# A change to a kernel

A Trainium2 kernel in raw Bass. Each change is traced through the code before it is run; then its result is given, and at the end why.

## The inputs

From the reference program:

~~~python
kernel_name = 'mk_recurrent_d2_jaxref_r8_fd8f37'
~~~

The reference program's inputs, by name, type and shape:

~~~text
L0_attn_x: float32 [4, 512, 512]
L0_attn_wq: float32 [512, 512]
L0_attn_wk: float32 [512, 128]
L0_attn_wv: float32 [512, 128]
L0_attn_wo: float32 [512, 512]
L0_ffn_W_gate: float32 [512, 8]
L0_ffn_b_gate: float32 [8]
L0_ffn_W_e: float32 [8, 512, 512]
L0_ffn_b_e: float32 [8, 512]
L1_attn_Lambda_ri: float32 [64, 2]
L1_attn_p_ri: float32 [64, 2]
L1_attn_q_ri: float32 [64, 2]
L1_attn_Vc_ri: float32 [64, 64, 2]
L1_attn_Ct_ri: float32 [1, 64, 2]
L1_attn_Bp: float32 [64, 1]
L1_attn_D: float32 [1]
L1_attn_log_step: float32 [1]
L1_ffn_weight: float32 [512, 512]
L1_ffn_weight_scale_inv: float32 [4, 4]
L1_ffn_bias: float32 [512]
~~~

## The kernel

This version passes the check below. Parts that the changes do not touch are left out, as marked.

~~~python
from contextlib import ExitStack
import numpy as np
import concourse.bass as bass
from concourse import mybir
from concourse.alu_op_type import AluOpType as ALU
ACT = mybir.ActivationFunctionType
AX = mybir.AxisListType
F32 = mybir.dt.float32
BF16 = mybir.dt.bfloat16
U32 = mybir.dt.uint32
F32R = mybir.dt.float32r
I32 = mybir.dt.int32
P = 128
NB, S, D = 4, 512, 512
KB = D // P
TPB = S // P
NT = NB * TPB
H, HD, KV = 32, 16, 8
R = H // KV
E, TOPK = 8, 2
NS = 64
MT = NT * TOPK + E - 1
MPB = -(-MT // NB)
EPS = 1e-5
NEG = -1.0e30
VW = 32
KVG = 2 * KV * HD + E
NQK = KB + 1
HALF = R // 2
BLOCKS = [(j, t) for j in range(TPB) for t in range(j, TPB)]
PAIRED = [((0, 0), (0, 1)), ((0, 2), (0, 3)), ((2, 2), (2, 3)), ((1, 1), (3, 3)), ((1, 2), (1, 3))]
# ... lines 32 to 41 stand in the diff
    token_tile = 0
    for kind in PLAN:
        units.append((kind, tile if kind == "x" else token_tile))
        tile, token_tile = tile + (kind == "x"), token_tile + (kind == "o")
    assert tile == MT
    work, at = {}, 0
    for b in range(NB):
        for h, counts in enumerate(QUARTERS[b]):
            for gap, n in enumerate(counts):
                work[b, h, gap] = [(*divmod(q, KB),) for q in range(at, at + n)]
                at += n
    assert at == KB * len(units)
    return units, work
UNITS, WORK = schedule()
def times_of(k):
    return {UNITS[n][1]: GAPS * (b * KV + h) + gap for (b, h, gap), quarters in WORK.items() for n, q in quarters
            if q == k and UNITS[n][0] == "x"}
def ended(b, h, *gaps):
    return [UNITS[n] for gap in gaps for n, k in WORK[b, h, gap] if k == KB - 1]
# ... lines 61 to 69 stand in the diff
def rows_plan():
    gathered, stored, loaded = {}, {}, {}
# ... lines 72 to 77 stand in the diff
        stored.setdefault(divmod(q, 2), []).append(m)
        gathered.setdefault((q // 2, 0) if q > 1 and q % 2 else (max(q // 2 - 1, 0), 2), []).append(m)
    return gathered, stored, loaded
GATHERED, STORED, LOADED = rows_plan()
COLS = {}
_at = 0
for _name, _n in (("ident", P), ("half", 1), ("eps", 1), ("minus", 1), ("mask", S), ("tri", P), ("cos", TPB * 8), ("sin", TPB * 8), ("s4", 16),
                  ("lower", E * E), ("i128", NT), ("i128m", MT + 1), ("tile", MT), ("iota", P), ("tilenum", TOPK * NT), ("part", 1), ("sel", E), ("less", 1)):
    COLS[_name] = (_at, _at + _n)
    _at += _n
NCONST = _at
NFIRST = COLS["minus"][1]
def constants():
    c = np.zeros((P, NCONST), np.float32)
    def put(name, a):
        c[:, COLS[name][0]:COLS[name][1]] = np.asarray(a, np.float32).reshape(-1, COLS[name][1] - COLS[name][0])
    p = np.arange(P)
    put("ident", np.eye(P))
    put("mask", np.where(np.arange(S)[None, :] - (S - P) > p[:, None], NEG, 0.0))
    put("tri", p[:, None] < p[None, :])
    freq = (np.float32(1.0) / np.float32(10000.0) ** (np.arange(0, HD, 2, dtype=np.float32) / np.float32(HD))).astype(np.float32)
    angle = (np.arange(S, dtype=np.float32)[:, None] * freq[None, :]).astype(np.float32).astype(np.float64)
    put("cos", np.cos(angle).reshape(TPB, P, 8).transpose(1, 0, 2).reshape(P, -1))
    put("sin", np.sin(angle).reshape(TPB, P, 8).transpose(1, 0, 2).reshape(P, -1))
    theta = 2 * np.pi * np.arange(D) / D
    s4 = np.stack([1 - np.cos(theta), np.sin(theta), (1 + np.cos(theta)) / 2, -np.sin(theta) / 2])
    put("s4", s4.reshape(4, KB, P).transpose(2, 0, 1).reshape(P, -1))
    put("lower", (np.arange(E)[None, :] < np.arange(E)[:, None]).reshape(1, -1))
    put("i128", P * np.arange(NT)[None, :])
    put("tile", np.arange(MT)[None, :])
    put("i128m", P * np.arange(MT + 1)[None, :])
    put("iota", (p % KB * 32 + p // KB)[None, :])
    put("tilenum", np.arange(TOPK * NT)[None, :] % NT)
    put("part", p)
    put("half", -0.5)
    put("eps", EPS)
    put("minus", -1.0)
    put("less", -1.0 * (p // 8 % 8 == 1))
    put("sel", np.arange(E)[None, :] == p[:, None] % 32)
    ang = 2 * np.pi * ((np.arange(D)[:, None] * np.arange(D)[None, :]) % D) / D
    dft = np.stack([np.cos(ang), -np.sin(ang)]) / D
    return c, dft.astype(np.float32)
def due(n):
    return not isinstance(n, int) or n > 0
def nth(b, u):
    return b * (TPB // 2) + u // 2 + 1
def alone(e):
    e.nop(nofuse=True)
def aligned(address):
    return (address + 31) // 32 * 32
class Steps:
    def __init__(self):
        self.base, self.k, self.loop, self.per, self.start = 0, 0, None, 0, 0
    def one(self):
        self.k += 1
        return 1
    def count(self):
        n = self.base + self.k
        assert n > 0
        return n if self.loop is None else (self.loop - self.start) * self.per + n
    def enter(self, loop, per, start=1):
        self.close()
        self.loop, self.per, self.start = loop, per, start
    def leave(self, start, end):
        assert self.k == self.per, (self.k, self.per)
        self.base += self.per * (end - start)
        self.loop, self.k = None, 0
    def close(self):
        self.base += self.k
        self.k = 0
def build(nc, x_d, wq_d, wk_d, wv_d, wo_d, wg_d, bg_d, we_d, be_d, lam_d, p_d, q_d, vct_d, ct_d, bp_d, dd_d,
          step_d, wft_d, sc_d, bf_d, const_d, dft_d, out_d):
    ctx = ExitStack()
    with ctx:
        def sb(name, shape, dt=F32):
            return ctx.enter_context(nc.sbuf_tensor(name, shape, dt))
        def ps(name, shape, dt=F32):
            return ctx.enter_context(nc.psum_tensor(name, shape, dt))
        def sem(name):
            return ctx.enter_context(nc.semaphore(name))
# ... lines 158 to 191 left out
        slots = sb("slots", [P, TOPK, NT], U32)
# ... lines 193 to 287 left out
        first, second = picks[:, 0], picks[:, 1]
# ... lines 289 to 354 left out
        def dve_a(e, st):
# ... lines 356 to 360 left out
            def ranks(b, piece):
# ... lines 362 to 383 left out
                if piece == 3:
                    e.wait_ge(dve_steps, st.count())
                    f, s = first[:, of_all, :], second[:, of_all, :]
# ... lines 387 to 408 left out
            def rotate(b, u, name, last=None):
# ... lines 410 to 412 left out
                for i, table in enumerate(("cos", "sin")):
                    o4 = rt[:, u % 2, i, off:off + w].rearrange("p (h c d) -> p h c d", h=heads, c=2)
                    tab = const(table)[:, u * 8:u * 8 + 8].unsqueeze(1).unsqueeze(1)
                    if last is not None and i == 1:
                        e.wait_ge(dve_steps, st.count())
                        v.tensor_tensor(o4, x4, tab.to_broadcast([P, heads, 2, 8]), ALU.mult).then_inc(last, 1)
# ... lines 419 to 888 left out
        def dve_slots(e, st):
# ... lines 890 to 911 left out
            v.tensor_copy(slots[:, :, :], slot_f).then_inc(dve_steps, st.one())
            e.wait_ge(dve_steps, st.count())
            v.tensor_scalar(slot_r, slots[:, :, :], P - 1, None, ALU.bitwise_and).then_inc(dve_steps, st.one())
# ... lines 915 to 1062 left out
        def load_stack(e, b, h):
# ... lines 1064 to 1076 left out
            keys, queries, loaded = kt[:, h // 2 % 2, h % 2], qt[:, h // 2 % 2, h % 2], b_ld[h % 4]
            k_rows = qk_d[b][:, D + HD * h:D + HD * (h + 1), :]
            q_rows = qk_d[b][:, R * HD * h:R * HD * (h + 1), :].rearrange("c (s i r) t -> c s i (r t)", s=2, r=HALF)
            for s in range(2):
                for piece, (of_q, of_k) in enumerate(((0, 0), (0, 1), (1, 0))):
                    at = 64 * s + HD * piece
                    if b or h > 1:
                        e.dma_start(keys[at:at + HD].bitcast(F32), k_rows[of_k]).then_inc(loaded, 16)
                    e.dma_start(queries[at:at + HD].bitcast(F32).rearrange("i r t -> i (r t)"), q_rows[of_q, s]).then_inc(loaded, 16)
# ... lines 1086 to 1125 left out
            def next_gather(b, h, slot):
                for m in GATHERED.get((b * NG + h, slot), ()):
                    gather(m)
            values(0)
            for b in range(NB):
                go(b)
            st.close()
        QUERIES_OF = ((3,), (3,), (2, 0), (2, 0), (1, 1))
        LOWEST = -3.0e38
        def first_half(b, h, n):
            return (n + (b * NG + h < 2)) % 2, n // 2
        def turned_at(b, h):
            return bank[(0, 1)[h] if b * NG + h < 2 else 4][:, 0:P]
        def maxima(e, b, h, n):
            v = nc.vector
            s, kind = first_half(b, h, n)
            if n == 0 and due(at := nth_of(1, b, h, 0)):
                e.wait_ge(b_mx, at)
            e.wait_ge(b_s1, nth_of(NJ, b, h, n + 1))
            scores_in = s1_bank(b, h, n)
            at, heads = 0, (0, 1) if kind == 4 else (kind % 2,) * 2
            queries = QUERIES_OF[kind]
            for r, q in zip(heads, queries):
                w = P * (q + 1)
                part = scores_in[:, at:at + w]
                i = v.tensor_tensor_reduce(out=part, in0=part, in1=const("mask")[:, S - w:], scale=1.0, scalar=LOWEST, op0=ALU.add, op1=ALU.max,
                                           accum_out=row_max[:, HALF * s + r, q:q + 1])
                at += w
            i.then_inc(b_m, 1)
        def maxima_columns(e, b, h):
            e.wait_ge(b_m, nth_of(NJ, b, h, NJ))
            rows = row_max.rearrange("p (s r) t -> p s (r t)", s=2)
            nc.vector.tensor_copy(m_cols[:, :, 0:2], rows.unsqueeze(2).to_broadcast([P, 2, 2, HALF * TPB])).then_inc(b_mx, 1)
        def maxima_rows(e, st, b, h):
            v = nc.vector
            e.wait_ge(b_tm, nth_of(1, b, h, 1))
            if due(at := nth_of(32, b, h, 0)):
                e.wait_ge(b_mr, at)
            v.tensor_copy(m_high[:, :], turned_at(b, h)).then_inc(dve_steps, st.one())
            e.wait_ge(dve_steps, st.count())
            v.scalar_tensor_tensor(out=m_rows[:, :], in0=m_high[:, :].bitcast(F32), scalar=const("less"), in1=turned_at(b, h),
                                   op0=ALU.mult, op1=ALU.add).then_inc(b_me, 1)
        def dve_b(e, st):
            v = nc.vector
            def rows_of(b, h):
                e.wait_ge(b_pv, nth_of(4, b, h, 4))
                if due(at := nth_of(1, b, h, 0)):
                    e.wait_ge(b_on, at)
                v.transpose(oe.rearrange("p q c -> p (q c)"), bank[4]).then_inc(b_o, 1)
            def normalise(b, h):
                e.wait_ge(b_o, nth_of(1, b, h, 1))
                v.reciprocal(rsum, oe[:, :, HD]).then_inc(dve_steps, st.one())
                if h % 2 == 0 and due(at := b * PAIRS + h // 2):
                    e.wait_ge(b_o2, at)
                e.wait_ge(dve_steps, st.count())
                v.tensor_tensor(o2[:, :, h % 2 * HD:(h % 2 + 1) * HD], oe[:, :, 0:HD], rsum.unsqueeze(2).to_broadcast([P, QB, HD]), ALU.mult)\
                    .then_inc(b_on, 1)
            def pair_rows(b, i):
                e.wait_ge(b_on, nth_of(1, b, 2 * i, 2))
                if due(at := (b - 1 if i == 0 else b) * TPB):
                    e.wait_ge(b_p, at)
                v.transpose(ot[:, (b * PAIRS + i) % (PAIRS + 1)].rearrange("p t f -> p (t f)"), o2.rearrange("p q c -> p (q c)")).then_inc(b_o2, 1)
            def divided(b, h):
                normalise(b, h)
                if h % 2:
                    pair_rows(b, h // 2)
            def finish(b, h):
                rows_of(b, h)
                divided(b, h)
            def expert_x(m):
                e.wait_ge(m_xl[m % 2], 16 * (m // 2 + 1))
                if m > 1:
                    e.wait_ge(m_y, m - 1)
                v.transpose(xgt[:, m % 2].rearrange("p (c t r) -> p t c r", t=KB, c=KB), xg[m % 2].rearrange("p (t c k) -> p t c k", t=KB, c=KB))\
                    .then_inc(m_xt, 1)
            def go(b):
                for h in range(1 if b == 0 else 0, NG):
                    following = next_group(b, h, 1) if b * NG + h + 1 < NB * NG else None
                    after = next_group(b, h, 2) if b * NG + h + 2 < NB * NG else None
                    if following:
# ... lines 1206 to 1211 stand in the diff
                    if following:
                        for n in (7, 8, 9):
                            maxima(e, *following, n)
                        maxima_columns(e, *following)
                    if later:
                        normalise(*done)
                    if following:
                        maxima_rows(e, st, *following)
                    if later and done[1] % 2:
                        pair_rows(done[0], done[1] // 2)
                    for m in TURNS.get((b, h, 0), ()):
                        expert_x(m)
                    if after:
                        for n in (0, 1, 2):
                            maxima(e, *after, n)
                    if (b, h) == (NB - 1, NG - 1):
                        dve_tap_parts(e)
                        dve_scale(e)
                        dve_taps(e, st)
                        dve_scaled_high(e)
                        dve_scaled_low(e)
                        finish(b, h)
                        prepared(e, st, 0)
                    dve_s4(e, st, b, h)
                    if b == 0 and h in (2, 3):
                        numerators(e, st, h - 2)
                    for m in TURNS.get((b, h, 1), ()):
                        expert_x(m)
            for b in range(NB):
                go(b)
            st.close()
        def projected(e, b, u, from_bank=7):
            e.wait_ge(b_p, b * TPB + (u + 1))
            nc.scalar.copy(s_tok[:, b, u, :], bank[from_bank]).then_inc(b_s, 1)
        def exps(e, b, h, n):
            s, i = n % 2, n // 2
            e.wait_ge(b_s2, nth_of(NJ, b, h, n + 1))
            if due(at := nth_of(4, b, h, VALUES_OF[i] - 4)):
                e.wait_ge(b_pv, at)
            first, second = (BLOCKS.index(block) for block in PAIRED[i])
            nc.scalar.activation(pt[:, s, first:second + 1:second - first].rearrange("p c r q -> p c (r q)"),
                         s2_bank(b, h, n).rearrange("p (c x) -> p c x", c=2), ACT.Exp, scale=HD ** -0.5).then_inc(b_e, 1)
        def act_b(e):
            a = nc.scalar
            def expert_y(m):
                e.wait_ge(m_y, m + 1)
                if m > 1:
                    e.wait_ge(m_st[m % 2], 16 * (m // 2))
                a.activation(yo[:, m % 2, :], bank[7], ACT.Relu).then_inc(m_ye, 1)
            def results(b, h, *gaps):
                for kind, n in ended(b, h, *gaps):
                    if kind == "x":
                        expert_y(n)
                    else:
                        projected(e, n // TPB, n % TPB)
            def go(b):
                for h in range(1 if b == 0 else 0, NG):
                    following = next_group(b, h, 1) if b * NG + h + 1 < NB * NG else None
                    for n in (0, 1, 2, 3):
                        exps(e, b, h, n)
                    results(b, h, 0)
                    for n in (4, 5, 6):
                        exps(e, b, h, n)
                    early = len(WORK[b, h, 1]) > TURN_AFTER
                    if following and early:
                        maximum_rows(e, *following, 1)
                    results(b, h, 1)
                    exps(e, b, h, 7)
                    if following and not early:
                        maximum_rows(e, *following, 1)
                    for n in (8, 9):
                        exps(e, b, h, n)
                    results(b, h, 2, 3)
            for b in range(NB):
                go(b)
                if b == 0:
                    for half in range(2):
                        e.wait_ge(a_ps[half], 16 * NB)
            for u in range(2):
                gate(e, 0, u)
# ... lines 1292 to 1368 left out
        def pe_b(e):
# ... lines 1370 to 1372 left out
            def bank_free(n):
                if n > 0:
                    kind, done = UNITS[n - 1]
                    e.wait_ge(m_ye if kind == "x" else b_s, done + 1)
# ... lines 1377 to 1393 left out
                    e.wait_ge(b_wo, 16 * 2 * R)
                e.wait_ge(b_o2, b * PAIRS + k + 1)
                i = t.matmul(bank[to], ot[:, (b * PAIRS + k) % (PAIRS + 1), u, :], wo[:, k, :], start=(k == 0), stop=(k == KB - 1))
                if k == KB - 1:
                    i.then_inc(b_p, 1)
            def quarters(b, h, gap, first=0, end=None):
                for n, k in WORK[b, h, gap][first:end]:
                    kind, at = UNITS[n]
                    if k == 0:
                        bank_free(n)
                    if kind == "x":
                        expert(at, k)
                    else:
                        project(at // TPB, at % TPB, k)
            ex = {}
            def go(b):
                for h in range(1 if b == 0 else 0, NG if b < NB - 1 else NG - 1):
                    following = next_group(b, h, 1)
                    after = next_group(b, h, 2) if b * NG + h + 2 < NB * NG else None
                    scores(e, (3, 4, 5, 6), following, (0, 1, 2, 3), (b, h))
                    quarters(b, h, 0)
                    scores(e, (7, 8, 9), following, (4, 5, 6), (b, h))
                    quarters(b, h, 1, 0, TURN_AFTER)
                    turn_maxima(e, *following)
                    quarters(b, h, 1, TURN_AFTER)
                    scores(e, (0, 1, 2), after, (7, 8, 9), (b, h))
                    quarters(b, h, 2)
                    for j in ORDER:
                        values(e, b, h, j)
                    quarters(b, h, 3)
            def last_group(b, h):
                taken = (0, 0), (0, 1), (0, 2), (1, 0), (1, 1), (1, 2), (2, 0), (2, 1), (2, 2), (3, 0), (3, 1), (3, 2)
                def fill(first, end):
                    for u, k in taken[first:end]:
                        if (u, k) == (0, 0):
                            e.wait_ge(m_ye, MT)
                        if (u, k) == (1, 0):
                            e.wait_ge(b_me, NB * NG)
                        if (u, k) == (2, 0):
                            e.wait_ge(b_e, NB * NG * NJ)
                        project(b, u, k, PROJECT_BANK[u])
                e.wait_ge(b_m, NB * NG * NJ)
                fill(0, 2)
                scores(e, (), None, (0, 1, 2), (b, h))
                fill(2, 3)
                scores(e, (), None, (3, 4), (b, h))
                pe_taps(e, 0)
                scores(e, (), None, (5, 6, 7), (b, h))
                values(e, b, h, ORDER[0])
                fill(3, 4)
                scores(e, (), None, (8, 9), (b, h))
                pe_taps(e, 1)
                fill(4, 5)
                values(e, b, h, ORDER[1])
                fill(5, 6)
                values(e, b, h, ORDER[2])
                fill(6, 7)
                values(e, b, h, ORDER[3])
                fill(7, 12)
            for b in range(NB):
                go(b)
            last_group(NB - 1, NG - 1)
            return project
        def sp_b(e):
            def shuffles(b, h, place):
                for m in LOADED.get((b * NG + h, place), ()):
                    e.wait_ge(m_xs[m % 3], 16 * (m // 3 + 1))
                    if m > 1:
                        e.wait_ge(m_xt, m - 1)
                    if m == 1:
                        e.wait_ge(m_be, 9)
                    e.dma_start(xg[m % 2], x_rows[m]).then_inc(m_xl[m % 2], 16)
                for m in STORED.get((b * NG + h, place), ()):
                    e.wait_ge(m_x[m % 3], 16 * (m // 3 + 1))
                    e.dma_start(x_quarters[m], xr[m % 3].rearrange("p (c f) -> p c f", c=KB)).then_inc(m_xs[m % 3], 16)
            def stores(b, h, *gaps):
                for kind, m in ended(b, h, *gaps):
                    if kind == "x":
                        e.wait_ge(m_ye, m + 1)
                        e.dma_start(y_t[m], yo[:, m % 2, :]).then_inc(m_st[m % 2], 16)
# ... lines 1474 to 1479 stand in the diff
                    shuffles(b, h, 1)
                    if b * NG + h + 4 < NB * NG:
                        load_stack(e, *next_group(b, h, 4))
                    stores(b, h, 2, 3)
                    transform(b, h)
                    if (b, h) in STORES:
                        store_parts(e, NB - 1, STORES.index((b, h)))
                    if (b, h) in WEIGHTS:
                        out_weights(WEIGHTS.index((b, h)))
            STORES, WEIGHTS = [(0, 2), (0, 4)], [(0, 1), (0, 3), (0, 5), (0, 6)]
            TABLE = {1: (0,), 2: (1,), 3: (2,), 4: (3, 4), 5: (5, 6), 6: (7,)}
            def transform(b, h):
                for n in TABLE.get(h, ()) if b == NB - 1 else ():
                    if n == 0:
                        e.wait_ge(b_v, NB)
                        for half in range(2):
                            e.wait_ge(a_ps[half], 16 * NB)
                    c, k = divmod(n, KB)
                    if n == KB + 1:
                        for m in range(MT - 3, MT):
                            e.wait_ge(m_xs[m % 3], 16 * (m // 3 + 1))
                    e.dma_start(dft[c][:, k, :], dft_d[c, k * P:(k + 1) * P]).then_inc(c_dft, 16)
            def out_weights(r):
                for g in range(2):
                    at = VW * r + HD * g
                    e.dma_start(wo[at:at + HD], wo_d.rearrange("(k g r d) n -> g r d k n", g=2, r=R, d=HD)[g, r]).then_inc(b_wo, 16)
            for s in range(2):
                maximum_rows(e, 0, 0, s)
            for par in range(2):
                e.wait_ge(a_kvg[par], NT // 2)
            for x in (E - 2, E - 1):
                load_expert(e, x)
            for h in (2, 3):
                load_stack(e, 0, h)
            for b in range(NB):
                go(b)
        w_lin, c_x, c_g_o = w_e[:, 0], w_e[:, 1], w_e[:, 7]
        c_y = w_e[:, 2:4].rearrange("p e (t k) d -> p (e t) k d", k=TOPK)
        dft = [v_tok.rearrange("p b u n -> p (b u n)").rearrange("p (k n) -> p k n", k=KB), s_tok[:, NB - 1]]
        c_xn = w_e[:, 6, 0:2]
        c_g, c_o = c_g_o[:, 0:2], c_g_o[:, 2:4]
        c_xh = parts("c_xh", [P, 2, KB, P], "arena", 0)
        c_xl = parts("c_xl", [P, 2, KB, P], "arena", 2 * D)
        w_high = parts("w_high", [P, KB, D], "arena", OT_END)
        w_low = parts("w_low", [P, KB, D], "w_e", 0)
        toep_high = parts("toep_high", [P, D], "arena", OT_END + KB * D)
        toep_low = parts("toep_low", [P, D], "toep", 0)
        c_st = take([P, TPB, 8])
        c_mv = take([P, TPB, 2])
        c_rstd = take([P, TPB, 1])
        c_shift = take([P, TPB, 1])
        c_scale = take([P, KB, KB])
        c_bias = be_f
        taps = take([P, P + D], restart=2 * 2 * D)
        c_dft = sem("c_dft")
        c_w, c_ws, c_ts = sem("c_w"), sem("c_ws"), sem("c_ts")
        c_lo = sems("c_lo", 2)
        c_ld, c_ga = sems("c_ld", TPB), sems("c_ga", TPB)
        c_gate, c_x1, c_stat, c_root, c_r, c_n = (sems(n, 2) for n in ("c_gate", "c_x1", "c_stat", "c_root", "c_r", "c_n"))
        c_tr, c_te, c_lin, c_conv, c_pre, c_sil, c_prod, c_done = (
            sems(n, 2) for n in ("c_tr", "c_te", "c_lin", "c_conv", "c_pre", "c_sil", "c_prod", "c_done"))
        c_out = sems("c_out", TPB)
        def gate(e, b, u):
            e.wait_ge(c_ga[u], b * 32 + 32)
            nc.scalar.activation(c_y[:, u, 1, :], c_y[:, u, 0, :], ACT.Silu, scale=1.0 / TOPK).then_inc(c_gate[u % 2], 1)
        def sp_c(e):
            e.wait_ge(m_y, MT)
            e.dma_start(w_lin, wft_d.rearrange("(k p) n -> p k n", p=P)).then_inc(c_w, 16)
            e.dma_start(c_bias, bf_d.partition_broadcast(P)).then_inc(c_w, 16)
            e.dma_start(c_scale, sc_d.partition_broadcast(P)).then_inc(c_w, 16)
            for u in range(TPB):
                e.dma_start(c_x[:, u, :], x_t[u]).then_inc(c_ld[u], 16)
            sp_taps(e)
            def store(b, u):
                e.wait_ge(c_done[u % 2], nth(b, u))
                e.dma_start(out_t[b * TPB + u], c_o[:, u % 2, :]).then_inc(c_out[u], 16)
            def go(b, more):
                for u in range(TPB):
                    if more:
                        e.wait_ge(c_x1[u % 2], nth(b, u))
# ... lines 1560 to 1572 left out
        def rows(e, b, u):
# ... lines 1574 to 1583 left out
            e.indirect_dma_start(c_y[:, u, 0, :], None, y_d, bass.IndirectOffsetOnAxis(ap=slots[:, 0, n:n + 1], axis=0))\
             .then_inc(c_ga[u], 16)
        def more_rows(e, b, u):
# ... lines 1587 to 1589 left out
            e.indirect_dma_start(c_y[:, u, 0, :], None, y_d, bass.IndirectOffsetOnAxis(ap=slots[:, 1, n:n + 1], axis=0),
# ... lines 1591 to 1862 left out
~~~

## The check

Each version is built for the chip and then run in the instruction-level simulator with its race detector on. The run must end, and the outputs must be finite and agree with the reference within bounds. A version can fail by a data race, a semaphore race, a deadlock, NaN or inf, wrong values, a read of memory that it has not written, or a refusal by the build. The simulator fills memory that was never written with NaN and refuses most reads of bytes that still belong to an earlier tile.

## Change 1, to the kernel above

~~~diff
--- before.py
+++ after.py
@@ -32,10 +32,11 @@
 ORDER = [0, 2, 3, 1]
 GAPS = 4
 TURN_AFTER = 3
-PLAN = "x" * 12 + ("ooxoo" + "x" * 9) * 2 + "ooxoo" + "x" * 6
+PLAN = "x" * 13 + ("ooxoo" + "x" * 9) * 2 + "ooxoo" + "x" * 5
 BACK, EIGHT, FRONT, SIX = (2, 2, 2, 0), (2, 4, 2, 0), (2, 3, 1, 0), (2, 2, 2, 0)
 NONE = (0,) * GAPS
-SIZES = [NONE, (0, 0, 2, 2)] + [BACK, EIGHT, EIGHT, FRONT] * 6 + [SIX, SIX] + [BACK, EIGHT, FRONT, NONE]
+FIVE, SEVEN = (2, 2, 1, 0), (2, 3, 2, 0)
+SIZES = [NONE, (0, 3, 4, 0)] + [BACK, EIGHT, EIGHT, FRONT] * 6 + [FIVE, FIVE] + [BACK, SEVEN, FRONT, NONE]
 QUARTERS = [SIZES[KV * b:KV * (b + 1)] for b in range(NB)]
 def schedule():
     units, tile = [], 0
@@ -61,9 +62,9 @@
 def turns():
     first, last, at = times_of(0), times_of(KB - 1), {}
     for m in range(MT):
-        free = last[m - 2] if m > 1 else GAPS
+        free = last[m - 2] if m > 1 else 2
         slots = [t for t in range(free, first[m]) if t % GAPS in (1, 2)]
-        t = max([t for t in slots if t < first[m] - 1] or slots)
+        t = max([t for t in slots if t < first[m] - 1 and m > 1] or slots)
         at.setdefault((t // (GAPS * KV), t // GAPS % KV, t % GAPS - 1), []).append(m)
     return at
 TURNS = turns()
@@ -72,6 +73,11 @@
     places = {m: (b * KV + h, slot) for (b, h, slot), tiles in TURNS.items() for m in tiles}
     for m in range(MT):
         g, slot = places[m - 2] if m > 1 else (0, 1)
+        if m < 2:
+            gathered.setdefault((0, 0), []).append(m)
+            stored.setdefault((0, 0), []).append(m)
+            loaded.setdefault((0, 2), []).append(m)
+            continue
         q = 2 * g + 1 if slot == 0 else 2 * (g + 1)
         loaded.setdefault(divmod(q, 2), []).append(m)
         q -= 2 if m > 3 else 1
@@ -1206,6 +1212,8 @@
                         for n in (3, 4, 5, 6):
                             maxima(e, *following, n)
                     done, later = next_group(b, h, -1), h > 0 and following
+                    if done == (0, 0):
+                        expert_x(0)
                     rows_of(*done)
                     if not later:
                         divided(*done)
@@ -1474,6 +1482,7 @@
             def go(b):
                 for h in range(NG):
                     shuffles(b, h, 0)
+                    shuffles(b, h, 2)
                     if b * NG + h + 1 < NB * NG:
                         maximum_rows(e, *next_group(b, h, 1), 0)
                     stores(b, h, 0, 1)
~~~

### Trace

1. The hunks, in order.
- `PLAN` and `SIZES` change: 13 leading tiles, 5 trailing tiles, group 1 becomes `(0, 3, 4, 0)`, and `FIVE` and `SEVEN` are new. This re-times uses of bank 7, `xgt`, `yo`, `m_y`, `m_ye` and `b_p`.
- `turns()` lets tiles 0 and 1 start at time 2 and drops the one-slot margin for them.
- `rows_plan()` places tiles 0 and 1 by hand: gather (0,0), store (0,0), load (0,2). This touches `xr`, `xg`, `m_x`, `m_xs`, `m_xl`.
- `dve_b` calls `expert_x(0)` when `done == (0, 0)`. This touches `xgt[:, 0]` and `m_xt`.
- `sp_b` calls `shuffles(b, h, 2)`.

2. Do the asserts hold? Tiles: 13 + 2·(1+9) + 1 + 5 = 39 = MT. Units: 39 + 12 = 51, so 204 quarters. Sizes: 7 + 6·28 + 5 + 5 + 6 + 7 + 6 = 204. The list has 2 + 24 + 2 + 4 = 32 groups. `assert tile == MT` and `assert at == KB * len(units)` both hold.

3. First quarters. Group 1 gap 1 holds q0–q2, which is tile 0 with k 0–2, at time 5. Gap 2 holds q3–q6: (0,3), (1,0), (1,1), (1,2), at time 6. Group 2 holds q7,8 | q9,10 | q11,12. So first[0]=5, last[0]=6, first[1]=6, last[1]=8, first[2]=8, first[3]=10.

4. `turns()` by hand. Tile 0: range(2,5) leaves t=2, key (0,0,1). Tile 1: range(2,6) leaves 2 and 5; the maximum is 5, key (0,1,0). Tile 2: range(6,8) leaves 6, key (0,1,1). Tile 3: range(8,10) leaves 9. Tile 4: range(10,13) leaves 10. Tile 5: range(13,14) leaves 13. None is empty. The 28-quarter blocks (seven units per four groups) repeat this pattern; "o" units only widen the ranges.

5. Key (0,0,1) is a visit that `go` never makes, because `range(1 if b == 0 else 0, NG)` starts at 1. Is tile 0 lost? `if done == (0, 0): expert_x(0)` runs at (0,1), where `next_group(0, 1, -1)` is (0,0). That value of `done` occurs once, so tile 0 is turned exactly once, before tile 1 at (0,1,0).

6. Why so early in DVE's stream? PE now runs `quarters(b, h, 1, 0, TURN_AFTER)` with tile 0 before `turn_maxima`, while DVE's `maxima_rows` waits for `b_tm`. If tile 0 were turned after `maxima_rows`, PE and DVE would wait for each other. The new call precedes `rows_of` and `maxima_rows`, so that cycle is absent. Tile 1 is turned after `maxima_rows`; PE needs it only in gap 2, after `turn_maxima`.

7. ACT in group 1: `early = len(WORK[b, h, 1]) > TURN_AFTER` is 3 > 3, false, so `maximum_rows` follows `exps(7)`. In gap 2, PE finishes tile 0 and `bank_free(1)` waits for `m_ye` ≥ 1. ACT signals it in `results(b, h, 2, 3)`, after exps 8 and 9. Their scores were issued by PE before quarters gap 2. The wait can be met, and bank 7 is read before tile 1 overwrites it.

8. `rows_plan` by hand. Gathers: (0,0) [0,1]. Stores: (0,0) [0,1]. Loads: (0,2) [0,1]. Tile 2: places (0,1), q=2, load (1,0), store (0,1), gather (0,2). Tile 3: places (1,0), q=3, load (1,1), store (1,0), gather (0,2). Tile 4: places (1,1), q=4, load (2,0), store (1,0), gather (0,2). On SP, `shuffles(0,0,0)` stores 0 and 1 and `shuffles(0,0,2)` then loads them, so each store precedes the load that waits for it. The new call finds only key (0,2), because all other places come from `divmod(q, 2)`.

9. Do the later loads cycle with DVE? Load 2 at SP (1,0) waits for `m_xt` ≥ 1, raised by `expert_x(0)`. That needs only load 0 and the DVE work printed before it, for group (0,2), whose stacks were loaded before `go`. Load 3 at (1,1) waits for `m_xt` ≥ 2, after SP issued `maximum_rows` for (0,2). Load 4 at (2,0) waits for 3, from `expert_x(2)` at the end of DVE's group 1, which needs load 2 and `m_y` ≥ 1. The chain advances.

10. Semaphore values: load 2 raises `m_xl[0]` from 16 to 32 only after `m_xt` ≥ 1, which follows DVE's wait for 16. The stores of 0 and 3 share `m_xs[0]`; load 3 waits for the full 32. The Trainium skill's DMA page warns against two transfers in flight filling one count. Whether gather 3 waits for store 0 to leave `xr[0]` is in `gather`, which is left out.

11. SP's early wait. Load 1 does `e.wait_ge(m_be, 9)` at (0,0), ahead of `maximum_rows(0,1,0)`; it formerly stood at (1,0). Could `m_be` need that transfer? Its increments are left out, as are `gather` and the place where Pool calls `next_gather(0, 0, 0)`. No printed line makes such a cycle.

12. Does load 0 into `xg[0]`, or tile 0's first use of bank 7 one gap earlier, meet an older reader? The allocations of `xg`, `xgt` and `xr` and the earlier users of bank 7 are left out. The load still waits for `m_xs[0]` ≥ 16, hence for the gather; tile 0's turn waits for `m_xl[0]`.

13. Projections. Batch 0: units 13, 14, 16, 17. q52 falls in group 8 gap 1, q55 in gap 2. `pair_rows(0,3)` runs at group 8 through `divided`, since `later` is false at h=0, so `b_o2` ≥ 4 comes. q71 ends the batch at group 11 gap 1; `pair_rows(1,1)` waits for `b_p` ≥ 4 at group 12. Batch 1 ends at q127, group 19, before group 20. Batch 2 ends at q183, group 27 gap 1, before group 28 needs `b_p` ≥ 12.

14. Tail. Tiles 34–38 start at q184, 188, 192, 196, 200, times 110, 113, 116, 118, 121. Turns: 106, 110, 114, 117, 118. Tile 37: range(116,118) leaves 117. Tile 38 ends at q203, group 30 gap 2, so `e.wait_ge(m_ye, MT)` in the last group can be met. Tile 38's store is at (28,0), before `transform` waits for it at group 29.

15. Weighing. The counts close, the turn keys except (0,0,1) are all visited, and the PE/DVE cycle at group 1 is cut by the new `expert_x(0)`. The riskiest new access is the load of `xg` at SP (0,0), held by `e.wait_ge(m_xs[m % 3], 16 * (m // 3 + 1))` and, for tile 1, `m_be`. Should it fail, a deadlock over the moved waits or a race on reused space comes first. The printed lines point to a pass.

Verdict before the run: it passes the check (chance of passing: 64 in 100).

### Result

The version deadlocked.

~~~text
DeadlockException: Deadlock detected!
simulate(): machine quiescent with 5 timeline(s) still parked — deadlock:
  Core 0: ACT waits for DVE, DVE waits for PE, PE waits for ACT.
  The program has branches, so an instruction said to be still to come may never run.
  Core 0: ACT is stuck at I-5238 (DMACopy, kernel.py:1095): b_me (Sem179) is 4 and must be >= 5. DVE I-1824 (TensorScalarPtr, kernel.py:1172) would add 1, but comes 2 instructions after I-1821, where DVE is stuck; 27 more instructions would add to it.
  Core 0: DVE is stuck at I-1821 (EventSemaphore, just before kernel.py:1170): b_tm (Sem178) is 4 and must be >= 5. PE I-7782 (Matmult, kernel.py:1359) would add 1, but comes 7 instructions after I-12215, where PE is stuck; 27 more instructions would add to it.
  Core 0: PE is stuck at I-12215 (FusedRegOps, just before kernel.py:1393): m_ye (Sem195) is 3 and must be >= 4. ACT I-5241 (Activation, kernel.py:1268) would add 1, but comes 2 instructions after I-5238, where ACT is stuck; 35 more instructions would add to it.
  Core 0: PL is stuck at I-4165 (EventSemaphore, just before kernel.py:1108): b_e (Sem185) is 37 and must be >= 38. ACT I-5244 (Activation, kernel.py:1260) would add 1, but comes 4 instructions after I-5238, where ACT is stuck; 282 more instructions would add to it.
  Core 0: SP is stuck at I-326 (DMACopy, kernel.py:1095): b_me (Sem179) is 4 and must be >= 5. DVE I-1824 (TensorScalarPtr, kernel.py:1172) would add 1, but comes 2 instructions after I-1821, where DVE is stuck; 27 more instructions would add to it.
~~~

## Why change 1 failed

Another version passed the same check. Against the failing version:

~~~diff
--- before.py
+++ after.py
@@ -35,8 +35,7 @@
 PLAN = "x" * 13 + ("ooxoo" + "x" * 9) * 2 + "ooxoo" + "x" * 5
 BACK, EIGHT, FRONT, SIX = (2, 2, 2, 0), (2, 4, 2, 0), (2, 3, 1, 0), (2, 2, 2, 0)
 NONE = (0,) * GAPS
-FIVE, SEVEN = (2, 2, 1, 0), (2, 3, 2, 0)
-SIZES = [NONE, (0, 3, 4, 0)] + [BACK, EIGHT, EIGHT, FRONT] * 6 + [FIVE, FIVE] + [BACK, SEVEN, FRONT, NONE]
+SIZES = [NONE, (0, 3, 5, 0)] + [BACK, EIGHT, EIGHT, FRONT] * 5 + [BACK, EIGHT, SIX, FRONT] + [SIX, SIX] + [BACK, SIX, FRONT, NONE]
 QUARTERS = [SIZES[KV * b:KV * (b + 1)] for b in range(NB)]
 def schedule():
     units, tile = [], 0
~~~

The code decides this. At group 3, `EIGHT` puts four quarters in gap 1, so PE runs three, including any `bank_free`, before `turn_maxima`. ACT's `early` is 4 > 3, so `maximum_rows` precedes `results(b, h, 1)`.

In the failing version group 1 takes q0–q6 and group 2 q7–q12. Group 3 splits q13,14 | q15–q18 | q19,20. q15 is tile 3's last quarter; q16 opens tile 4. Before `turn_maxima`, `bank_free(4)` waits for `m_ye` ≥ 4. Only `expert_y(3)` raises it, in `results(b, h, 1)`. ACT stands before that in `maximum_rows`, needing `b_me` ≥ 5; DVE's `maxima_rows` needs `b_tm` from PE's `turn_maxima`. That is the printed ACT–DVE–PE cycle; SP and PL wait behind it.

The repair gives group 1 eight quarters, `(0, 3, 5, 0)`. Group 3's gap 1 becomes q16–q19, exactly tile 4; tile 3 ends at q15 in gap 0, and `results(b, h, 0)` frees the bank before `maximum_rows`. The later sizes keep the sum at 204. This cures the cycle. These semaphore waits would hang a chip too.

The trace in hindsight. Step 7 is true of group 1 but stopped there. It evaluated `early` only for group 1, "3 > 3, false", and never for an `EIGHT` group, where it is true. Step 3 stopped at group 2, and step 4 let "The 28-quarter blocks" repeat for turn ranges without asking where a unit ends inside gap 1. Step 6 noted the `turn_maxima`/`maxima_rows` dependence, but tested it only for tiles 0 and 1 at group 1. Step 15's "The printed lines point to a pass" therefore did not follow, though its counts do close.

One more group, counted with `WORK[b, h, 1][first:end]`, would have shown q15 | q16 straddling tiles before `turn_maxima`. In the earlier passing kernel group 1 held four quarters, so group 3's gap 1 was q12–q15, one whole tile. That alignment protected the same lines. The remaining counts in steps 2, 13 and 14 hold.

To carry over. When a change shifts the running quarter count of a static schedule, recheck every gap that takes the early branch: a unit boundary among the quarters issued before `turn_maxima` must not need a bank release that ACT issues only after waiting for that turn's result.
